# A change to a kernel

A Trainium2 kernel in raw Bass. Each change is traced through the code before it is run; then its result is given, and at the end why.

## The inputs

From the reference program:

~~~python
kernel_name = 'mk_adj_resnorm_d2_adj_r2_7e97f9'
_drawn_inputs = setup_inputs
def setup_inputs(seed: int=0):
    np.random.seed(seed)
    _w = jnp.asarray
    def _rec_inputs():
        import jax
        import jax.numpy as jnp
        _gk = jax.random.key(seed)
        x = -0.000929 + 1 * jax.random.normal(jax.random.fold_in(_gk, 1), (8192, 64), jnp.float32)
        _w = (1.0 + jnp.arange(8192, dtype=jnp.float32)) ** (-0.5)
        _w = _w / _w.mean()
        _pij = jnp.clip(0.000244141 * _w[:, None] * _w[None, :], 0.0, 1.0)
        _a = jax.random.uniform(jax.random.fold_in(_gk, 2), (8192, 8192)) < _pij
        _af = _a.astype(jnp.float32)
        adj = _af
        return (x, adj)
    x, adj = _rec_inputs()
    def _L0_gnn_setup():
        import jax, jax.numpy as jnp
        import numpy as np
        N, D_IN, D_OUT = (8192, 64, 64)
        AVG_DEG = 32.0
        L2_EPS = 1e-12
        key = jax.random.key(seed)
        kx, ka, kw, kb = jax.random.split(key, 4)
        X = jax.random.normal(kx, (N, D_IN), dtype=jnp.float32)
        adj = (jax.random.uniform(ka, (N, N)) < AVG_DEG / N).astype(jnp.float32)
        bound = 1.0 / np.sqrt(2 * D_IN)
        W = jax.random.uniform(kw, (2 * D_IN, D_OUT), dtype=jnp.float32, minval=-bound, maxval=bound)
        b = jax.random.uniform(kb, (D_OUT,), dtype=jnp.float32, minval=-bound, maxval=bound)
        return {'X': X, 'adj': adj, 'W': W, 'b': b}
    _L0_gnn_all = _L0_gnn_setup()
    _L0_gnn_in = {k: v for k, v in _L0_gnn_all.items() if k in ('W', 'b')}
    del _L0_gnn_all
    def _L1_gnn_setup():
        import jax, jax.numpy as jnp
        import numpy as np
        HOP = 2
        N = 8192
        HIDDEN = 64
        key = jax.random.key(seed)
        k1, k2, k3 = jax.random.split(key, 3)
        user_embs = jax.random.normal(k1, (N, HIDDEN), dtype=jnp.float32)
        adj = jax.random.uniform(k2, (N, N), dtype=jnp.float32)
        limit = float(np.sqrt(6.0 / (2 * HIDDEN + HIDDEN)))
        W = jax.random.uniform(k3, (HOP, 2 * HIDDEN, HIDDEN), dtype=jnp.float32, minval=-limit, maxval=limit)
        return {'user_embs': user_embs, 'adj': adj, 'W': W}
    _L1_gnn_all = _L1_gnn_setup()
    _L1_gnn_in = {k: v for k, v in _L1_gnn_all.items() if k in ('W',)}
    del _L1_gnn_all
    return {'x': x, 'adj': adj, 'L0_gnn_W': _L0_gnn_in['W'], 'L0_gnn_b': _L0_gnn_in['b'], 'L1_gnn_W': _L1_gnn_in['W']}
def setup_inputs(seed=0):
    import zlib
    import numpy as np
    out = dict(_drawn_inputs(seed))
    spreads = {}
    factors = {}
    for name, (base, spread) in spreads.items():
        noise = np.random.default_rng([zlib.crc32(name.encode()), seed]).standard_normal(out[name].shape)
        drawn = base * np.exp(spread * noise) if base else spread * noise
        out[name] = jnp.asarray(drawn.astype(out[name].dtype))
    for name, factor in factors.items():
        out[name] = (out[name] * factor).astype(out[name].dtype)
    return out
~~~

## The kernel

This version passes the check below. Parts that the changes do not touch are left out, as marked.

~~~python
from contextlib import ExitStack
import concourse.bass as bass
from concourse import mybir
ALU = mybir.AluOpType
ACT = mybir.ActivationFunctionType
AX = mybir.AxisListType
F32 = mybir.dt.float32
BF16 = mybir.dt.bfloat16
F8 = mybir.dt.float8e4
U8 = mybir.dt.uint8
U32 = mybir.dt.uint32
P = 128
N = 8192
D = 64
BLK = 1024
NB = N // BLK
TB = BLK // P
HALF = BLK // 2
QH = TB // 2
NW = BLK // 16
STEPS = 2 * NB
ALL = STEPS * NB
PAIRS = NB // 2
TWO_A = NB * (NB + 1)
XHI, XMID, XLO, YLO, YHI, YMID, PARTS = 0, 64, 128, 192, 256, 320, 384
GROUPS = 3
ORDER_LOW = [7, 6, 5, 4, 3, 2, 1, 0]
ORDER_HIGH = [7, 0, 1, 2, 6, 5, 4, 3]
ORDER_LAST = [7, 0, 1, 2, 3, 4, 5, 6]
LARGE_SLOT = [4] + [(I + 2) % 4 for I in range(1, NB)]
SMALL_SLOT = [5, 1, 2, 0]
USES_1, USES_2 = 6, 4
LN_EPS = 1e-5
L2_EPS = 1e-12
def gnn_kernel(nc, x, adj, w0, b0, w1, out):
# ... lines 36 to 38 left out
    with ExitStack() as ctx:
        def sb(name, shape, dt):
            return ctx.enter_context(nc.sbuf_tensor(name, shape, dt))
        def psum(name, shape, dt):
            return ctx.enter_context(nc.psum_tensor(name, shape, dt))
        def sem(name):
            return ctx.enter_context(nc.semaphore(name))
        packed = sb("packed", [P, NB * NB * 2 * TB * NW], U8)
        raw = sb("raw", [P, 4, 2 * BLK], F32)
        marks = sb("marks", [P, 2, QH, BLK], F8)
        planes = sb("planes", [P, 2, TB, HALF], F8)
        feats = sb("feats", [P, N // P, PARTS], BF16)
        zpart = sb("zpart", [P, NB, TB * D], F32)
        agg = [sb(f"agg{g}", [P, BLK], F32) for g in range(GROUPS)]
        featT = sb("featT", [D, BLK], F32)
# ... lines 54 to 56 left out
        sq = agg[0][:, 0:TB * D]
        rest = agg[1][:, 0:TB * D]
        xin = agg[2][:, 0:TB * D]
        nonzero = sb("nonzero", [P, NB * TB, NB], F32)
# ... lines 61 to 64 left out
        PLANES, MARKS = 4, 5
# ... lines 66 to 73 left out
        bias = sb("bias", [P, D], F32)
# ... lines 75 to 82 left out
        rdeg = sb("rdeg", [P, TB], F32)
        mean = sb("mean", [P, TB], F32)
        stat = sb("stat", [P, TB], F32)
        root = sb("root", [P, TB], F32)
# ... lines 87 to 96 left out
        ps_epi = psum("ps_epi", [P, HALF], F32)
        banks = [ps_epi, ps_pack]
        consts = sem("consts")
# ... lines 100 to 103 left out
        raw_landed = [sem(f"raw_landed{u}") for u in range(4)]
        marked = sem("marked")
        counted = sem("counted")
        pack_done = sem("pack_done")
# ... lines 108 to 113 left out
        x_ready = sem("x_ready")
        x1_ready = sem("x1_ready")
# ... lines 116 to 118 left out
        epi_filled = sem("epi_filled")
        epi_drained = sem("epi_drained")
        chain = sem("chain")
        stat_ready = sem("stat_ready")
        root_ready = sem("root_ready")
        y_ready = sem("y_ready")
# ... lines 125 to 147 left out
        def pass_wait(eng):
            eng.sem_inc(passed, 1)
        def tiles(ap):
            return ap.rearrange("p (t d) -> p t d", d=D)
        def spread(ap):
            return ap.unsqueeze(2).to_broadcast([P, TB, D])
        def part(J, col):
            return feats[:, bass.ds(J * TB, TB), col:col + D]
        def bytes_of(J, I, h):
            width = TB * NW
            return packed[:, bass.ds(((J * NB + I) * 2 + h) * width, width)]
        def words_of(J, I, h):
            width = TB * NW
            ap = packed[:, bass.ds(((J * NB + I) * 2 + h) * width, width)].bitcast(U32)
            return ap.rearrange("p (a n) -> p a n", a=TB)
        def at_one(J):
            return J * STEPS
        def at_two(jj):
            return jj * (jj + 1) + ALL
        def at_three(m):
            return m * 18 + (ALL + TWO_A)
        C1, C2A, C2B = 30, 2, 8
        EPI_2 = USES_1 * NB
        CH_2A = C1 * NB
        CH_2B = CH_2A + C2A * NB
        BITS = 1 + 2 * QH
        CONSTS = 4
        WEIGHTS = 16 * 15
        GC = [22, 5, 12]
        CHECK = 6
        NT = N // P
        CHUNKS = N // BLK
        g_base = [3, 3 + GC[0] * NT, 3 + (GC[0] + GC[1]) * NT]
        def unless_binary(eng):
            eng.wait_ge(checked, CHECK)
            return eng.value_load(wrong_int[:, :], min_val=0, max_val=1 << 24)
        block = ctx.enter_context(nc.Block())
        @block.sync
        def _(sp):
            def load_step(J, I, n, first):
                for u in range(4):
                    if not first:
                        sp.wait_ge(counted, 4 * n + (u - 3))
                        pass_wait(sp)
                    sp.dma_start(raw[:, u, :].rearrange("p (q c) -> p q c", q=2),
                                 adj_t[J, I, :, 2 * u:2 * u + 2, :]).then_inc(raw_landed[u], 16)
            def load_block(J, order, first=False):
                for k, I in enumerate(order):
                    load_step(J, I, J * NB + k, first and k == 0)
                    if k == 5:
                        if not first:
                            sp.wait_ge(src_read, J)
                        sp.dma_start(tiles(src[:, :]), x_t[J]).then_inc(src_landed, 16)
            load_block(0, ORDER_LOW, first=True)
            with sp.Fori(1, 4) as J:
                load_block(J, ORDER_LOW)
            with sp.Fori(4, NB - 1) as J:
                load_block(J, ORDER_HIGH)
            load_block(NB - 1, ORDER_LAST)
            with sp.Fori(0, PAIRS) as m:
                for n, J in enumerate((7 - m, m)):
                    sp.wait_ge(out_ready, m * 2 + (n + 1))
                    pass_wait(sp)
                    sp.dma_start(out_t[J], tiles(result[n])).then_inc(out_stored[n], 16)
            for n in range(2):
                sp.wait_ge(out_stored[n], 16 * PAIRS)
            with sp.If(unless_binary(sp) > 0):
                sp.wait_ge(product_done, ALL + TWO_A + NB * (NB + 1))
                sp.sem_inc(stored, 16)
                sp.dma_start(features[0][:, :, 0:D], x.rearrange("(t p) d -> p t d", p=P)).then_inc(x_landed, 16)
                for L in range(3):
                    with sp.Fori(0, NT) as J:
                        m = J + L * NT
                        for c in range(CHUNKS):
                            sp.wait_ge(turned_chunk, m * CHUNKS + (c + 1))
                            pass_wait(sp)
                            sp.dma_start(raw[:, c % 2, 0:BLK], adj[bass.ds(J * P, P), c * BLK:(c + 1) * BLK]
                                         ).then_inc(chunk_landed[c % 2], 16)
                        if L == 2:
                            sp.wait_ge(steps, J * GC[2] + (g_base[2] + GC[2]))
                            pass_wait(sp)
                            sp.dma_start(out[bass.ds(J * P, P), :], z[:, 0:D]).then_inc(stored, 16)
                sp.wait_ge(stored, 16 * (NT + 1))
        @block.scalar
        def _(act):
# ... lines 233 to 242 left out
            ]:
                act.dma_start(dst, src_ap).then_inc(weights_landed, 16)
            def count_block(J, order):
                for k, I in enumerate(order):
                    for u in range(4):
                        act.wait_ge(marked, J * 4 * NB + (4 * k + u + 1))
                        for q in range(2):
                            words = raw[:, u, q * BLK:(q + 1) * BLK]
                            ins = act.activation(words, words.bitcast(U32), ACT.Sign,
                                                 accum_out=nonzero[:, bass.ds(J * TB + (2 * u + q), 1), I])
                        ins.then_inc(counted, 1)
            with act.Fori(0, 4) as J:
                count_block(J, ORDER_LOW)
            with act.Fori(4, NB - 1) as J:
                count_block(J, ORDER_HIGH)
            count_block(NB - 1, ORDER_LAST)
            def save_turned(b):
                for half in range(2):
                    act.wait_ge(epi_filled, b * USES_2 + (EPI_2 + 1 + half))
                    act.activation(featT[:, half * HALF:(half + 1) * HALF], banks[half][0:D, :],
                                   ACT.Copy).then_inc(turn_saved, 1)
            def save_sums(b, done, groups):
                act.wait_ge(epi_filled, b * USES_2 + EPI_2)
                pass_wait(act)
                for h in range(2):
                    act.wait_ge(product_done, done + (h - 1))
                    for g in groups:
                        ins = act.activation(agg[g][:, h * HALF:(h + 1) * HALF], acc[g][:, h, :], ACT.Copy,
                                             scale=0.5)
                    ins.then_inc(acc_saved, 1)
            def take_tanh(b, ap):
                act.wait_ge(weigh_read, b * 2 + 2)
                act.activation(ap, ap, ACT.Tanh).then_inc(tanh_done, 1)
            act.wait_ge(x1_ready, NB)
            save_turned(0)
            save_sums(0, at_two(1), [1, 2])
# ... lines 279 to 300 left out
        def _(pool):
# ... lines 302 to 312 left out
            def split_feats(J, ap, col, lo, count, base, done, rest=rest):
                pool.tensor_copy(part(J, col), tiles(ap)).then_inc(split, 1)
                pool.wait_ge(split, count * 4 + (base + 1))
                pass_wait(pool)
                pool.tensor_tensor(tiles(rest), tiles(ap), part(J, col), ALU.subtract).then_inc(split, 1)
                pool.wait_ge(split, count * 4 + (base + 2))
                pool.tensor_copy(part(J, col + D), tiles(rest)).then_inc(split, 1)
                pool.wait_ge(split, count * 4 + (base + 3))
                pass_wait(pool)
                pool.tensor_tensor(part(J, lo), tiles(rest), part(J, col + D), ALU.subtract).then_inc(split, 1)
                pool.wait_ge(split, count * 4 + (base + 4))
                pool.sem_inc(done, 1)
            def power(n):
                pool.wait_ge(stat_ready, n)
                pool.tensor_tensor(root[:, :], stat[:, :], minus_half[:, :], ALU.pow).then_inc(root_ready, 1)
            for k, I in enumerate(ORDER_LOW):
                if k > 0:
                    pool.dma_start(tiles(xin), x_t[I]).then_inc(xin_landed, 16)
                pool.wait_ge(xin_landed, 16 * (k + 1))
                split_feats(I, xin, XHI, XLO, k, 0, x_ready)
            pool.memset(feats[:, :, YHI:YHI + 2 * D], 0.0).then_inc(consts, 1)
            pool.memset(minus_half[:, :], -0.5).then_inc(consts, 1)
            pool.memset(ident[:, :], 0.0).then_inc(consts, 1)
            pool.wait_ge(consts, 3)
            pool.affine_select(out=ident[:, :], in_=ident[:, :], compare_op=ALU.not_equal, fill=1.0,
                               base=0, pattern=[[-1, P]], channel_multiplier=1).then_inc(consts, 1)
            def epilogue_one(J):
                power(J * 2 + 1)
                power(J * 2 + 2)
                pool.wait_ge(y_ready, J + 1)
                split_feats(J, z[:, :], YHI, YLO, J, 4 * NB, x1_ready)
            with pool.Fori(0, NB - 1) as J:
# ... lines 345 to 348 left out
            def add_parts(J, into, hi, mid, lo, n, done):
                pool.tensor_tensor(tiles(into), part(J, hi), part(J, mid), ALU.add).then_inc(summed, 1)
                pool.wait_ge(summed, n)
                pass_wait(pool)
                pool.tensor_tensor(tiles(into), tiles(into), part(J, lo), ALU.add).then_inc(done, 1)
            def split_x2(b):
                pool.wait_ge(tanh_done, b + 1)
                pass_wait(pool)
                split_feats(7 - b, z[:, :], XHI, XLO, b, 8 * NB, x2_ready, rest=rest_x2)
            def src_free(b):
                pool.wait_ge(epi_filled, b * USES_2 + (EPI_2 - 2))
                pass_wait(pool)
            add_parts(7, src[:, :], YHI, YMID, YLO, 1, own_ready)
# ... lines 362 to 368 left out
            def sum_x1(m, n):
                add_parts((7 - m, m)[n], x1_sum[n], YHI, YMID, YLO, m * 4 + (NB + 3 + (0, 1)[n]), x1_sum_ready)
            def pair_three(m, last=False):
                src_free(m * 2 + (NB + 1))
                add_parts(m, src[:, :], XHI, XMID, XLO, m * 4 + (NB + 2), own_ready)
                pool.wait_ge(x1_used, m * 2)
                pass_wait(pool)
                sum_x1(m, 0)
                sum_x1(m, 1)
                power(m * 2 + (2 * NB + 1))
                if not last:
                    src_free(m * 2 + (NB + 2))
                    add_parts(6 - m, src[:, :], XHI, XMID, XLO, m * 4 + (NB + 5), own_ready)
                power(m * 2 + (2 * NB + 2))
# ... lines 383 to 385 left out
            with pool.If(unless_binary(pool) > 0):
                def general_power(value):
                    pool.wait_ge(steps, value)
                    pool.tensor_tensor(root[:, 0:1], stat[:, 0:1], minus_half[:, 0:1], ALU.pow).then_inc(rooted, 1)
                with pool.Fori(0, NT) as J:
                    general_power(J * GC[0] + (g_base[0] + 12))
# ... lines 392 to 395 left out
        def _(pe):
            def pack(J, s):
                h = s % 2
                pe.wait_ge(marked, J * (2 * STEPS) + (2 * s + 2))
                if not (isinstance(J, int) and s == 0):
                    pe.wait_ge(pack_saved, J * STEPS + s)
                pe.wait_ge(bits_ready, BITS)
                pass_wait(pe)
                for a in range(TB):
                    for q in range(QH):
                        mm = pe.matmul(ps_pack[:, a * NW:(a + 1) * NW], marks[:, h, q, a * P:(a + 1) * P],
                                       pow2[:, q, :], start=q == 0, stop=q == QH - 1)
                mm.then_inc(pack_done, 1)
            def multiply(I, h, groups, start, moving=planes, stationary=None, opens=()):
                pass_wait(pe)
                for a in range(TB):
                    for g in groups:
                        own = feats[:, I * TB + a, g * P:(g + 1) * P] if stationary is None else stationary(a, g)
                        mm = pe.matmul(acc[g][:, h, :], own, moving[:, h, a, :],
                                       start=(start or g in opens) and a == 0, stop=a == TB - 1,
                                       skip_group_check=True)
                return mm
            def turn(half, bank):
                pe.wait_ge(consts, CONSTS)
                pass_wait(pe)
                for t in range(4):
                    tile = 4 * half + t
                    mm = pe.transpose(bank[0:D, t * P:(t + 1) * P], src[:, tile * D:(tile + 1) * D],
                                      ident[:, :])
                mm.then_inc(epi_filled, 1)
            def weigh(bank, first_tile, count, products, width):
                pe.wait_ge(weights_landed, WEIGHTS)
                pass_wait(pe)
                for t in range(count):
                    rows = slice((first_tile + t) * P, (first_tile + t + 1) * P)
                    for n, (lhs, w, col) in enumerate(products):
                        at = t * width + col
                        mm = pe.matmul(bank[:, at:at + w.shape[1]], lhs[:, rows], w, start=n == 0,
                                       stop=n == len(products) - 1, skip_group_check=True)
                mm.then_inc(epi_filled, 1)
            own = featT[:, :]
            ONE = [(own, w_self[:, :], 0), (agg[0], w_a0[:, :], 0), (agg[1], w_a1[:, :], 0), (agg[2], w_y[:, :], D)]
            TWO = [(agg[1], w_b1[:, :], 0), (agg[2], w_y[:, :], 0), (own, w_y_self[:, :], 0), (agg[0], w_x2[:, :], D)]
            THREE = [(agg[0], w_x2[:, :], 0), (agg[1][0:D, :], w_x2[0:D, :], 0), (own, w_x2_self[:, :], 0)]
            def epilogue_one(J, piece):
                base = J * USES_1
                if piece == 0:
                    pe.wait_ge(src_landed, J * 16 + 16)
                if piece == 2:
                    pe.wait_ge(acc_saved, J * 2 + 2)
                pe.wait_ge(epi_drained, base + piece)
                if piece < 2:
                    turn(piece, ps_epi)
                else:
                    weigh(ps_epi, 2 * (piece - 2), 2, ONE, 3 * D)
            def block_one(J, order, first=False, last=False):
                opening = 1 if order[1] == 0 else 0
                for s in range(STEPS):
                    k, h = divmod(s, 2)
                    I = order[k]
                    if not (last and s == STEPS - 1):
                        pack(J, s + 1)
                    pe.wait_ge(planes_ready, J * STEPS + (s + 1))
                    if k == 0 and not first:
                        pe.wait_ge(acc_saved, J * 2 + (h - 1))
                    if k == 0 and h == 0 and first:
                        pe.wait_ge(lo_zeroed, 1)
                    pe.wait_ge(x_ready, k + 1 if first else NB)
                    least, most = (1, 3) if order is ORDER_LOW else (4, 6) if order is ORDER_HIGH else (7, 7)
                    if first or (least <= I and most <= I and k > 0):
                        groups = range(2)
                    elif k == 0:
                        groups = range(3 if opening == 0 else 2)
                        if opening == 0:
                            pe.wait_ge(consts, CONSTS)
                    elif I < least:
                        pe.wait_ge(x1_ready, I + 1)
                        groups = range(3)
                    else:
                        with pe.If(J > I):
                            pe.wait_ge(x1_ready, I + 1)
                            multiply(I, h, [2], False)
                        groups = range(2)
                    multiply(I, h, groups, k == 0, opens=[2] if k == opening else []).then_inc(product_done, 1)
                    if not first and s < 4:
                        epilogue_one(J - 1, s + 2)
                    if s >= STEPS - 2:
                        epilogue_one(J, s - (STEPS - 2))
# ... lines 484 to 492 left out
            pe.wait_ge(pack_saved, ALL)
            pe.wait_ge(counted, 2 * ALL)
            pe.wait_ge(checked, 3)
            pe.matmul(ps_pack[0:1, 0:ALL], ones[:, :], packsum[:, :], start=True, stop=False)
# ... lines 497 to 500 left out
            def turn_block(b):
                pe.wait_ge(own_ready, b + 1)
                for half in range(2):
                    if not isinstance(b, int) or b > 0:
                        pe.wait_ge(weigh_read, b * 2 + (half - 1))
                    turn(half, banks[half])
            def weigh_block(b, products, width):
                pe.wait_ge(acc_saved, b * 2 + (2 * NB + 2))
                pe.wait_ge(turn_saved, b * 2 + 2)
                for half in range(2):
                    weigh(banks[half], 4 * half, 4, products, width)
            def diagonal(jj, h):
                pe.wait_ge(planes_ready, at_two(jj) + (h + 1))
                pe.wait_ge(staged, jj + 1)
                pe.wait_ge(acc_saved, jj * 2 + (2 * NB - 1 + h))
                multiply(None, h, [1, 2], True,
                         stationary=lambda a, g: stage[:, a, (g - 1) * P:g * P]).then_inc(product_done, 1)
            pe.wait_ge(x2_ready, 1)
            diagonal(0, 0)
            diagonal(0, 1)
            pe.wait_ge(epi_drained, USES_1 * NB)
            pe.wait_ge(checked, 4)
            turn_block(0)
            with pe.Fori(1, NB) as jj:
# ... lines 525 to 527 left out
                for I in range(NB - 1, 0, -1):
                    with pe.If(jj > 7 - I):
                        for h in range(2):
                            pe.wait_ge(planes_ready, at_two(jj) + (2 * (7 - I) + h + 3))
                            pe.wait_ge(x2_ready, 9 - I)
                            multiply(I, h, range(3), False, slot[(7 - I) % 4],
                                     opens=[0] if I == NB - 1 else []).then_inc(product_done, 1)
                    if I == NB - 1:
                        turn_block(jj)
            def lower(done, I, h, where, b=None):
                pe.wait_ge(planes_ready, done + 1)
                if b is not None:
                    pe.wait_ge(acc_saved, b * 2 + (2 * NB - 1 + h))
                pe.wait_ge(x2_ready, NB + 1 if I == 0 else NB)
                multiply(I, h, range(2), b is not None, slot[where]).then_inc(product_done, 1)
            def pair_three(m, first=False):
                b = m * 2 + NB
                at = at_three(m)
# ... lines 546 to 572 left out
            with pe.If(unless_binary(pe) > 0):
# ... lines 574 to 576 left out
                for L in range(3):
                    with pe.Fori(0, NT) as J:
# ... lines 579 to 603 left out
                        pass_wait(pe)
                        if L == 0:
                            pe.matmul(acc[1][:, 0, 0:3 * D], featT[:, P:2 * P], w_self[:, :], start=True, stop=True)
                            pe.matmul(acc[1][:, 0, 0:D], featT[:, 0:P], w_a0[0:D, :], start=False, stop=True,
                                      skip_group_check=True).then_inc(small_done, 1)
                        else:
                            w, w_own = (w_y, w_y_self) if L == 1 else (w_x2, w_x2_self)
                            pe.matmul(acc[1][:, 0, 0:D], featT[:, P:2 * P], w_own[:, :], start=True, stop=False)
                            pe.matmul(acc[1][:, 0, 0:D], featT[:, 0:P], w[0:D, :], start=False,
                                      stop=True).then_inc(small_done, 1)
        @block.vector
        def _(dve):
            def mark(J, s, first=False):
                k, h = divmod(s, 2)
                for u in (2 * h, 2 * h + 1):
                    dve.wait_ge(raw_landed[u], J * (16 * NB) + 16 * (k + 1))
                    if not first:
                        dve.wait_ge(pack_done, J * STEPS + (s - 1))
                    out_ap = marks[:, h, 2 * (u % 2):2 * (u % 2) + 2, :].rearrange("p q c -> p (q c)")
                    dve.tensor_scalar(out_ap.bitcast(U8), raw[:, u, :], 1.0, 64.0, ALU.is_equal,
                                      ALU.mult).then_inc(marked, 1)
            def save_pack(J, s, I):
                dve.wait_ge(pack_done, J * STEPS + (s + 1))
                dve.tensor_scalar(bytes_of(J, I, s % 2), ps_pack[:, :], 1.0, None, ALU.mult, ALU.add,
                                  accum_out=packsum[:, bass.ds((J * NB + I) * 2 + s % 2, 1)]).then_inc(pack_saved, 1)
            def expand(J, I, h, used, wide=None):
                if used is not None:
                    dve.wait_ge(product_done, used)
                    pass_wait(dve)
                words = words_of(J, I, h)
                wide = planes[:, h, :, :].bitcast(U32) if wide is None else wide
                for bit in range(8):
                    shift, op = (6 - bit, ALU.logical_shift_left) if bit < 7 else (1, ALU.logical_shift_right)
                    ins = dve.tensor_scalar(wide[:, :, bit * NW // 4:(bit + 1) * NW // 4], words, shift,
                                            0x40404040, op, ALU.bitwise_and)
                ins.then_inc(planes_ready, 1)
            def save_acc(h, done, groups):
                dve.wait_ge(product_done, done)
                pass_wait(dve)
                for g in groups:
                    ins = dve.tensor_scalar(agg[g][:, h * HALF:(h + 1) * HALF], acc[g][:, h, :], 0.5, None, ALU.mult)
                ins.then_inc(acc_saved, 1)
            class Chain:
                def __init__(self, base, count=0):
                    self.base, self.count = base, count
                def wait(self):
                    dve.wait_ge(chain, self.base + self.count)
                    pass_wait(dve)
                def step(self, ins):
                    ins.then_inc(chain, 1)
                    self.count += 1
            def turned(c, use, half):
                dve.wait_ge(epi_filled, use + 1)
                pass_wait(dve)
                c.step(dve.tensor_copy(featT[:, half * HALF:(half + 1) * HALF], ps_epi[0:D, :]))
                c.wait()
                dve.sem_inc(epi_drained, 1)
            def layernorm(c, z=z[:, :]):
                c.wait()
                c.step(dve.tensor_reduce(mean[:, :], tiles(z), AX.X, ALU.add))
                c.wait()
                c.step(dve.tensor_scalar(mean[:, :], mean[:, :], -1.0 / D, None, ALU.mult))
                c.wait()
                c.step(dve.tensor_tensor(tiles(z), tiles(z), spread(mean[:, :]), ALU.add))
            def variance(c, z=z[:, :], sq=sq):
                c.wait()
                c.step(dve.tensor_tensor(sq, z, z, ALU.mult))
                c.wait()
                c.step(dve.tensor_reduce(stat[:, :], tiles(sq), AX.X, ALU.add))
                c.wait()
                c.step(dve.tensor_scalar(stat[:, :], stat[:, :], 1.0 / D, LN_EPS, ALU.mult, ALU.add))
                c.wait()
                dve.sem_inc(stat_ready, 1)
            def scale(c, root_count, z=z[:, :]):
                dve.wait_ge(root_ready, root_count)
                c.step(dve.tensor_tensor(tiles(z), tiles(z), spread(root[:, :]), ALU.mult))
                c.wait()
            def epilogue_one(J, piece):
                base = J * USES_1
                if piece < 4:
                    if piece == 0:
                        c = Chain(J * C1, 2)
                        dve.wait_ge(counted, J * (4 * NB) + 4 * NB)
                        c.step(dve.tensor_reduce(rdeg[:, :], nonzero[:, bass.ds(J * TB, TB), :], AX.X, ALU.add))
                        c.wait()
                        c.step(dve.tensor_scalar(rdeg[:, :], rdeg[:, :], 1.0, 1.0, ALU.add, ALU.max))
                        c.wait()
                        c.step(dve.reciprocal(rdeg[:, :], rdeg[:, :]))
                    c = Chain(J * C1, 5 + 3 * piece)
                    c.wait()
                    dve.wait_ge(epi_filled, base + (3 + piece))
                    cols = slice(2 * piece * D, (2 * piece + 2) * D)
                    ps = ps_epi[:, 0:6 * D].rearrange("p (t c) -> p t c", t=2)
                    c.step(dve.tensor_copy(tiles(zpart[:, J, cols]), ps[:, :, D:2 * D]))
                    c.step(dve.tensor_tensor(tiles(z[:, cols]), ps[:, :, 0:D],
                                             rdeg[:, 2 * piece:2 * piece + 2].unsqueeze(2).to_broadcast([P, 2, D]),
                                             ALU.mult))
                    c.wait()
                    c.step(dve.tensor_tensor(tiles(z[:, cols]), tiles(z[:, cols]), ps[:, :, 2 * D:3 * D], ALU.add))
                    c.wait()
                    dve.sem_inc(epi_drained, 1)
                elif piece == 4:
                    c = Chain(J * C1, 17)
                    c.step(dve.tensor_tensor(tiles(z[:, :]), tiles(z[:, :]),
                                             bias[:, :].unsqueeze(1).to_broadcast([P, TB, D]), ALU.add))
                    c.wait()
                    c.step(dve.scalar_tensor_tensor(sq, z[:, :], 0.0, z[:, :], ALU.max, ALU.mult))
                    c.wait()
                    c.step(dve.tensor_reduce(stat[:, :], tiles(sq), AX.X, ALU.add))
                    c.wait()
                    c.step(dve.tensor_scalar(stat[:, :], stat[:, :], L2_EPS ** 2, None, ALU.max))
                    c.wait()
                    dve.sem_inc(stat_ready, 1)
                elif piece == 5:
                    c = Chain(J * C1, 21)
                    dve.wait_ge(root_ready, J * 2 + 1)
                    c.step(dve.scalar_tensor_tensor(tiles(z[:, :]), tiles(z[:, :]), 0.0, spread(root[:, :]),
                                                    ALU.max, ALU.mult))
                    c.wait()
                    c.step(dve.tensor_tensor(z[:, :], z[:, :], src[:, :], ALU.add))
                    c.wait()
                    dve.sem_inc(src_read, 1)
                    layernorm(c)
                elif piece == 6:
                    variance(Chain(J * C1, 26))
                else:
                    c = Chain(J * C1, 29)
                    scale(c, J * 2 + 2)
                    dve.sem_inc(y_ready, 1)
            def block_one(J, order, first=False, last=False):
                for s in range(STEPS):
                    k, h = divmod(s, 2)
                    nxt = (order + [7])[(s + 1) // 2]
                    if not (last and s + 1 >= STEPS):
                        save_pack(J, s + 1, nxt) if s + 1 < STEPS else save_pack(J + 1, 0, nxt)
                        dve.wait_ge(pack_saved, J * STEPS + (s + 2))
                        over = s + 1 >= STEPS
                        expand(J + 1 if over else J, nxt, (s + 1) % 2, None if first and s == 0 else J * STEPS + s)
                    if not (last and s + 2 >= STEPS):
                        mark(J, s + 2)
                    if not first:
                        if s < 8:
                            epilogue_one(J - 1, s)
                    if k == NB - 1:
                        dve.wait_ge(x_ready, NB) if first else dve.wait_ge(x1_ready, J)
                        if first and h == 0:
                            dve.memset(agg[2][:, :], 0.0)
                        save_acc(h, J * STEPS + (s + 1), range(2 if first else 3))
                        turned(Chain(J * C1, h), J * USES_1 + h, h)
            dve.memset(feats[:, :, YLO:YLO + D], 0.0).then_inc(lo_zeroed, 1)
            mark(0, 0, first=True)
            mark(0, 1, first=True)
            save_pack(0, 0, 7)
            dve.wait_ge(pack_saved, 1)
            expand(0, 7, 0, None)
            block_one(0, ORDER_LOW, first=True)
            dve.memset(ones[:, :], 1.0).then_inc(checked, 1)
            dve.tensor_reduce(worth[:, :], pow2[:, :, :], AX.X, ALU.add).then_inc(checked, 1)
            dve.wait_ge(checked, 2)
            dve.tensor_scalar(worth[:, :], worth[:, :], -2.0, None, ALU.mult).then_inc(checked, 1)
            with dve.Fori(1, 4) as J:
                block_one(J, ORDER_LOW)
            with dve.Fori(4, NB - 1) as J:
                block_one(J, ORDER_HIGH)
            block_one(NB - 1, ORDER_LAST, last=True)
            for piece in range(8):
                epilogue_one(NB - 1, piece)
            dve.wait_ge(sums_ready, 1)
            dve.tensor_reduce(wrong[:, :], ps_pack[0:1, 0:ALL], AX.X, ALU.max,
                              apply_absolute_value=True).then_inc(checked, 1)
            dve.wait_ge(checked, 4)
            dve.tensor_copy(wrong_int[:, :], wrong[:, :]).then_inc(checked, 1)
            dve.wait_ge(checked, 5)
            dve.sem_inc(checked, 1)
            slot32 = [ap.bitcast(U32) for ap in slot]
            ring32 = ring.bitcast(U32)
            def stage_block(jj):
                dve.tensor_copy(stage[:, :, :], feats[:, bass.ds((7 - jj) * TB, TB), XLO:PARTS]).then_inc(staged, 1)
            def weighed(b, half):
                dve.wait_ge(epi_filled, b * USES_2 + (EPI_2 + 3 + half))
                pass_wait(dve)
                return slice(4 * half * D, (4 * half + 4) * D)
            def weighed_two(jj):
                J = 7 - jj
                dve.wait_ge(x2_ready, jj + 1)
                for half in range(2):
                    cols = weighed(jj, half)
                    ps = banks[half][:, :].rearrange("p (t c) -> p t c", t=4)
                    dve.tensor_tensor(tiles(z[:, cols]), ps[:, :, 0:D], tiles(zpart[:, J, cols]),
                                      ALU.add).then_inc(chain, 1)
                    dve.wait_ge(chain, jj * C2A + (CH_2A + 1 + half))
                    pass_wait(dve)
                    dve.tensor_copy(tiles(zpart[:, J, cols]), ps[:, :, D:2 * D]).then_inc(weigh_read, 1)
            dve.wait_ge(x1_ready, NB)
            dve.wait_ge(x2_ready, 1)
            dve.wait_ge(counted, 2 * ALL)
            dve.memset(agg[0][:, :], 0.0)
            stage_block(0)
            for h in range(2):
                expand(7, 7, h, ALL - 1 + h)
            with dve.Fori(1, NB) as jj:
                J = 7 - jj
# ... lines 806 to 818 left out
            def expand_three(J, I, n, where):
                for h in range(2):
                    expand(J, I, h, n + (h - 5), slot32[where][:, h])
            def weighed_three(m, n):
                J = (7 - m, m)[n]
                dve.wait_ge(out_stored[n], m * 16)
                pass_wait(dve)
                for half in range(2):
                    cols = weighed(m * 2 + (NB + n), half)
                    dve.tensor_tensor(result[n][:, cols], banks[half][:, 0:4 * D], zpart[:, J, cols],
                                      ALU.add).then_inc(weigh_read, 1)
            def finish_three(m, n):
                b = m * 2 + n
                c = Chain(b * C2B + CH_2B)
                dve.wait_ge(x1_sum_ready, b + 1)
                dve.wait_ge(tanh_done, b + (NB + 1))
                c.step(dve.tensor_tensor(result[n], result[n], x1_sum[n], ALU.add))
                layernorm(c, result[n])
                dve.sem_inc(x1_used, 1)
                variance(c, result[n], sq_out)
                scale(c, b + (2 * NB + 1), result[n])
                dve.sem_inc(out_ready, 1)
            def pair_three(m, first=False):
                at = at_three(m)
                for I in (1, 2):
# ... lines 844 to 873 left out
            with dve.If(unless_binary(dve) > 0):
# ... lines 875 to 880 left out
                class General:
                    def __init__(self, base):
                        self.base, self.count = base, 0
                    def step(self, ins):
                        ins.then_inc(steps, 1)
                        self.count += 1
                        dve.wait_ge(steps, self.base + self.count)
                        pass_wait(dve)
                zt, own, square = z[:, 0:D], src[:, 0:D], agg[2][:, 0:D]
                def general_norm(g, powers):
                    g.step(dve.tensor_reduce(mean[:, 0:1], zt, AX.X, ALU.add))
                    g.step(dve.tensor_scalar(mean[:, 0:1], mean[:, 0:1], -1.0 / D, None, ALU.mult))
                    g.step(dve.tensor_scalar(zt, zt, mean[:, 0:1], None, ALU.add))
                    g.step(dve.tensor_tensor(square, zt, zt, ALU.mult))
                    g.step(dve.tensor_reduce(stat[:, 0:1], square, AX.X, ALU.add))
                    g.step(dve.tensor_scalar(stat[:, 0:1], stat[:, 0:1], 1.0 / D, LN_EPS, ALU.mult, ALU.add))
                    dve.wait_ge(rooted, powers)
                    pass_wait(dve)
                    g.step(dve.tensor_scalar(zt, zt, root[:, 0:1], None, ALU.mult))
# ... lines 900 to 949 left out
def kernel(x, adj, L0_gnn_W, L0_gnn_b, L1_gnn_W):
    import numpy as np
    import concourse.bacc as bacc
    from concourse.bass_utils import run_bass_kernel_spmd
    nc = bacc.Bacc("TRN2", target_bir_lowering=False, num_devices=1)
    given = {"x": x, "adj": adj, "L0_gnn_W": L0_gnn_W, "L0_gnn_b": L0_gnn_b, "L1_gnn_W": L1_gnn_W}
    arrays = {f"in_{name}": np.ascontiguousarray(a) for name, a in given.items()}
    ins = [nc.dram_tensor(name, a.shape, mybir.dt.from_np(a.dtype), kind="ExternalInput").ap()
           for name, a in arrays.items()]
    out = nc.dram_tensor("out", (N, D), F32, kind="ExternalOutput").ap()
    gnn_kernel(nc, *ins, out)
    return run_bass_kernel_spmd(nc, [arrays], core_ids=[0]).results[0]["out"]
~~~

## The check

Each version is built for the chip and then run in the instruction-level simulator with its race detector on. The run must end, and the outputs must be finite and agree with the reference within bounds. A version can fail by a data race, a semaphore race, a deadlock, NaN or inf, wrong values, a read of memory that it has not written, or a refusal by the build. The simulator fills memory that was never written with NaN and refuses most reads of bytes that still belong to an earlier tile.

## Change 1, to the kernel above

~~~diff
--- before.py
+++ after.py
@@ -166,7 +166,7 @@
             return jj * (jj + 1) + ALL
         def at_three(m):
             return m * 18 + (ALL + TWO_A)
-        C1, C2A, C2B = 30, 2, 8
+        C1, C2A, C2B = 17, 2, 8
         EPI_2 = USES_1 * NB
         CH_2A = C1 * NB
         CH_2B = CH_2A + C2A * NB
@@ -449,7 +449,7 @@
                 else:
                     weigh(ps_epi, 2 * (piece - 2), 2, ONE, 3 * D)
             def block_one(J, order, first=False, last=False):
-                opening = 1 if order[1] == 0 else 0
+                opening = NB - 1 if first else 1 if order[1] == 0 else 0
                 for s in range(STEPS):
                     k, h = divmod(s, 2)
                     I = order[k]
@@ -462,12 +462,11 @@
                         pe.wait_ge(lo_zeroed, 1)
                     pe.wait_ge(x_ready, k + 1 if first else NB)
                     least, most = (1, 3) if order is ORDER_LOW else (4, 6) if order is ORDER_HIGH else (7, 7)
-                    if first or (least <= I and most <= I and k > 0):
+                    if k == opening and (first or k == 0):
+                        pe.wait_ge(consts, CONSTS)
+                        groups = range(3)
+                    elif first or most <= I:
                         groups = range(2)
-                    elif k == 0:
-                        groups = range(3 if opening == 0 else 2)
-                        if opening == 0:
-                            pe.wait_ge(consts, CONSTS)
                     elif I < least:
                         pe.wait_ge(x1_ready, I + 1)
                         groups = range(3)
@@ -613,15 +612,15 @@
                                       stop=True).then_inc(small_done, 1)
         @block.vector
         def _(dve):
-            def mark(J, s, first=False):
+            def mark(J, s, part, first=False):
                 k, h = divmod(s, 2)
-                for u in (2 * h, 2 * h + 1):
-                    dve.wait_ge(raw_landed[u], J * (16 * NB) + 16 * (k + 1))
-                    if not first:
-                        dve.wait_ge(pack_done, J * STEPS + (s - 1))
-                    out_ap = marks[:, h, 2 * (u % 2):2 * (u % 2) + 2, :].rearrange("p q c -> p (q c)")
-                    dve.tensor_scalar(out_ap.bitcast(U8), raw[:, u, :], 1.0, 64.0, ALU.is_equal,
-                                      ALU.mult).then_inc(marked, 1)
+                u = 2 * h + part
+                dve.wait_ge(raw_landed[u], J * (16 * NB) + 16 * (k + 1))
+                if not first:
+                    dve.wait_ge(pack_done, J * STEPS + (s - 1))
+                out_ap = marks[:, h, 2 * part:2 * part + 2, :].rearrange("p q c -> p (q c)")
+                dve.tensor_scalar(out_ap.bitcast(U8), raw[:, u, :], 1.0, 64.0, ALU.is_equal,
+                                  ALU.mult).then_inc(marked, 1)
             def save_pack(J, s, I):
                 dve.wait_ge(pack_done, J * STEPS + (s + 1))
                 dve.tensor_scalar(bytes_of(J, I, s % 2), ps_pack[:, :], 1.0, None, ALU.mult, ALU.add,
@@ -652,12 +651,6 @@
                 def step(self, ins):
                     ins.then_inc(chain, 1)
                     self.count += 1
-            def turned(c, use, half):
-                dve.wait_ge(epi_filled, use + 1)
-                pass_wait(dve)
-                c.step(dve.tensor_copy(featT[:, half * HALF:(half + 1) * HALF], ps_epi[0:D, :]))
-                c.wait()
-                dve.sem_inc(epi_drained, 1)
             def layernorm(c, z=z[:, :]):
                 c.wait()
                 c.step(dve.tensor_reduce(mean[:, :], tiles(z), AX.X, ALU.add))
@@ -678,81 +671,101 @@
                 dve.wait_ge(root_ready, root_count)
                 c.step(dve.tensor_tensor(tiles(z), tiles(z), spread(root[:, :]), ALU.mult))
                 c.wait()
-            def epilogue_one(J, piece):
-                base = J * USES_1
-                if piece < 4:
-                    if piece == 0:
-                        c = Chain(J * C1, 2)
-                        dve.wait_ge(counted, J * (4 * NB) + 4 * NB)
-                        c.step(dve.tensor_reduce(rdeg[:, :], nonzero[:, bass.ds(J * TB, TB), :], AX.X, ALU.add))
-                        c.wait()
-                        c.step(dve.tensor_scalar(rdeg[:, :], rdeg[:, :], 1.0, 1.0, ALU.add, ALU.max))
-                        c.wait()
-                        c.step(dve.reciprocal(rdeg[:, :], rdeg[:, :]))
-                    c = Chain(J * C1, 5 + 3 * piece)
+            def save_turned(J, half):
+                dve.wait_ge(epi_filled, J * USES_1 + (half + 1))
+                dve.tensor_copy(featT[:, half * HALF:(half + 1) * HALF], ps_epi[0:D, :]).then_inc(epi_drained, 1)
+            def degrees(J):
+                c = Chain(J * C1)
+                dve.wait_ge(counted, J * (4 * NB) + 4 * NB)
+                c.step(dve.tensor_reduce(rdeg[:, :], nonzero[:, bass.ds(J * TB, TB), :], AX.X, ALU.add))
+                c.wait()
+                c.step(dve.tensor_scalar(rdeg[:, :], rdeg[:, :], 1.0, 1.0, ALU.add, ALU.max))
+                c.wait()
+                c.step(dve.reciprocal(rdeg[:, :], rdeg[:, :]))
+                c.wait()
+            def weighed_one(J, pair):
+                c = Chain(J * C1, 3 + pair)
+                dve.wait_ge(epi_filled, J * USES_1 + (3 + pair))
+                cols = slice(2 * pair * D, (2 * pair + 2) * D)
+                ps = ps_epi[:, 0:6 * D].rearrange("p (t c) -> p t c", t=2)
+                dve.tensor_copy(tiles(zpart[:, J, cols]), ps[:, :, D:2 * D])
+                c.step(dve.tensor_tensor(tiles(z[:, cols]), ps[:, :, 0:D],
+                                         rdeg[:, 2 * pair:2 * pair + 2].unsqueeze(2).to_broadcast([P, 2, D]),
+                                         ALU.mult))
+                c.wait()
+                dve.tensor_tensor(tiles(z[:, cols]), tiles(z[:, cols]), ps[:, :, 2 * D:3 * D],
+                                  ALU.add).then_inc(epi_drained, 1)
+            def finish_one(J, n):
+                zt, sqt = tiles(z[:, :]), tiles(sq)
+                c = Chain(J * C1, 7 + n if n < 4 else 6 + n)
+                if n == 0:
+                    dve.wait_ge(epi_drained, J * USES_1 + USES_1)
+                elif n in (4, 12):
+                    dve.wait_ge(root_ready, J * 2 + (1 if n == 4 else 2))
+                else:
                     c.wait()
-                    dve.wait_ge(epi_filled, base + (3 + piece))
-                    cols = slice(2 * piece * D, (2 * piece + 2) * D)
-                    ps = ps_epi[:, 0:6 * D].rearrange("p (t c) -> p t c", t=2)
-                    c.step(dve.tensor_copy(tiles(zpart[:, J, cols]), ps[:, :, D:2 * D]))
-                    c.step(dve.tensor_tensor(tiles(z[:, cols]), ps[:, :, 0:D],
-                                             rdeg[:, 2 * piece:2 * piece + 2].unsqueeze(2).to_broadcast([P, 2, D]),
-                                             ALU.mult))
-                    c.wait()
-                    c.step(dve.tensor_tensor(tiles(z[:, cols]), tiles(z[:, cols]), ps[:, :, 2 * D:3 * D], ALU.add))
-                    c.wait()
-                    dve.sem_inc(epi_drained, 1)
-                elif piece == 4:
-                    c = Chain(J * C1, 17)
-                    c.step(dve.tensor_tensor(tiles(z[:, :]), tiles(z[:, :]),
-                                             bias[:, :].unsqueeze(1).to_broadcast([P, TB, D]), ALU.add))
-                    c.wait()
+                if n == 0:
+                    c.step(dve.tensor_tensor(zt, zt, bias[:, :].unsqueeze(1).to_broadcast([P, TB, D]), ALU.add))
+                elif n == 1:
                     c.step(dve.scalar_tensor_tensor(sq, z[:, :], 0.0, z[:, :], ALU.max, ALU.mult))
-                    c.wait()
-                    c.step(dve.tensor_reduce(stat[:, :], tiles(sq), AX.X, ALU.add))
-                    c.wait()
-                    c.step(dve.tensor_scalar(stat[:, :], stat[:, :], L2_EPS ** 2, None, ALU.max))
-                    c.wait()
-                    dve.sem_inc(stat_ready, 1)
-                elif piece == 5:
-                    c = Chain(J * C1, 21)
-                    dve.wait_ge(root_ready, J * 2 + 1)
-                    c.step(dve.scalar_tensor_tensor(tiles(z[:, :]), tiles(z[:, :]), 0.0, spread(root[:, :]),
-                                                    ALU.max, ALU.mult))
-                    c.wait()
+                elif n == 2:
+                    c.step(dve.tensor_reduce(stat[:, :], sqt, AX.X, ALU.add))
+                elif n == 3:
+                    dve.tensor_scalar(stat[:, :], stat[:, :], L2_EPS ** 2, None, ALU.max).then_inc(stat_ready, 1)
+                elif n == 4:
+                    c.step(dve.scalar_tensor_tensor(zt, zt, 0.0, spread(root[:, :]), ALU.max, ALU.mult))
+                elif n == 5:
                     c.step(dve.tensor_tensor(z[:, :], z[:, :], src[:, :], ALU.add))
-                    c.wait()
+                elif n == 6:
                     dve.sem_inc(src_read, 1)
-                    layernorm(c)
-                elif piece == 6:
-                    variance(Chain(J * C1, 26))
+                    c.step(dve.tensor_reduce(mean[:, :], zt, AX.X, ALU.add))
+                elif n == 7:
+                    c.step(dve.tensor_scalar(mean[:, :], mean[:, :], -1.0 / D, None, ALU.mult))
+                elif n == 8:
+                    c.step(dve.tensor_tensor(zt, zt, spread(mean[:, :]), ALU.add))
+                elif n == 9:
+                    c.step(dve.tensor_tensor(sq, z[:, :], z[:, :], ALU.mult))
+                elif n == 10:
+                    c.step(dve.tensor_reduce(stat[:, :], sqt, AX.X, ALU.add))
+                elif n == 11:
+                    dve.tensor_scalar(stat[:, :], stat[:, :], 1.0 / D, LN_EPS, ALU.mult,
+                                      ALU.add).then_inc(stat_ready, 1)
                 else:
-                    c = Chain(J * C1, 29)
-                    scale(c, J * 2 + 2)
-                    dve.sem_inc(y_ready, 1)
+                    dve.tensor_tensor(zt, zt, spread(root[:, :]), ALU.mult).then_inc(y_ready, 1)
+            def save_block(J, h):
+                save_acc(h, J * STEPS + (STEPS - 1 + h), range(3))
+                save_turned(J, h)
             def block_one(J, order, first=False, last=False):
                 for s in range(STEPS):
-                    k, h = divmod(s, 2)
                     nxt = (order + [7])[(s + 1) // 2]
-                    if not (last and s + 1 >= STEPS):
-                        save_pack(J, s + 1, nxt) if s + 1 < STEPS else save_pack(J + 1, 0, nxt)
+                    more = not (last and s + 1 >= STEPS)
+                    over = s + 1 >= STEPS
+                    late = 3 * (s - 5)
+                    if more:
+                        save_pack(J, s + 1, nxt) if not over else save_pack(J + 1, 0, nxt)
+                    if s == 0 and not first:
+                        save_block(J - 1, 1)
+                    if s == STEPS - 1:
+                        dve.wait_ge(x_ready, NB) if first else dve.wait_ge(x1_ready, J)
+                        save_block(J, 0)
+                    if more:
                         dve.wait_ge(pack_saved, J * STEPS + (s + 2))
-                        over = s + 1 >= STEPS
                         expand(J + 1 if over else J, nxt, (s + 1) % 2, None if first and s == 0 else J * STEPS + s)
-                    if not (last and s + 2 >= STEPS):
-                        mark(J, s + 2)
-                    if not first:
-                        if s < 8:
-                            epilogue_one(J - 1, s)
-                    if k == NB - 1:
-                        dve.wait_ge(x_ready, NB) if first else dve.wait_ge(x1_ready, J)
-                        if first and h == 0:
-                            dve.memset(agg[2][:, :], 0.0)
-                        save_acc(h, J * STEPS + (s + 1), range(2 if first else 3))
-                        turned(Chain(J * C1, h), J * USES_1 + h, h)
+                    if not first and s == 0:
+                        degrees(J - 1)
+                    if not first and 1 <= s < 5:
+                        weighed_one(J - 1, s - 1)
+                    for part in range(2):
+                        if not first and 0 <= late + part < 13:
+                            finish_one(J - 1, late + part)
+                        if not (last and s + 2 >= STEPS):
+                            mark(J, s + 2, part)
+                    if not first and 0 <= late + 2 < 13:
+                        finish_one(J - 1, late + 2)
             dve.memset(feats[:, :, YLO:YLO + D], 0.0).then_inc(lo_zeroed, 1)
-            mark(0, 0, first=True)
-            mark(0, 1, first=True)
+            for s in range(2):
+                for part in range(2):
+                    mark(0, s, part, first=True)
             save_pack(0, 0, 7)
             dve.wait_ge(pack_saved, 1)
             expand(0, 7, 0, None)
@@ -766,8 +779,12 @@
             with dve.Fori(4, NB - 1) as J:
                 block_one(J, ORDER_HIGH)
             block_one(NB - 1, ORDER_LAST, last=True)
-            for piece in range(8):
-                epilogue_one(NB - 1, piece)
+            save_block(NB - 1, 1)
+            degrees(NB - 1)
+            for pair in range(4):
+                weighed_one(NB - 1, pair)
+            for n in range(13):
+                finish_one(NB - 1, n)
             dve.wait_ge(sums_ready, 1)
             dve.tensor_reduce(wrong[:, :], ps_pack[0:1, 0:ALL], AX.X, ALU.max,
                               apply_absolute_value=True).then_inc(checked, 1)
~~~

### Trace

1. The hunks, in order.
   - `C1` goes from 30 to 17: `chain` bases, `CH_2A`, `CH_2B`.
   - PE `block_one`: `opening` is 7 for the first block; the group choice is rewritten. Touches `acc[2]`, `consts`, `feats` Y columns.
   - `mark` does one `u` per call: `raw`, `marks`, `marked`.
   - `turned` is removed; `save_turned` writes `featT` and increments `epi_drained` on completion.
   - DVE `epilogue_one` becomes `degrees`, `weighed_one`, `finish_one` (13 parts): `rdeg`, `zpart`, `z`, `sq`, `stat`, `root`, `mean`, `chain`, `stat_ready`, `src_read`, `y_ready`.
   - `block_one` on DVE: `save_block(J, 0)` at s=15, `save_block(J-1, 1)` at s=0 of the next block; the `agg[2]` memset goes.
   - The tail runs block 7's remaining pieces in straight line.

2. `C1`: `degrees` steps 3, `weighed_one` 4×1, `finish_one` n=0,1,2 steps 3, n=4..10 steps 7; n=3, 11 and 12 step none. The total is 17. The bases are 7,8,9 for n=0..2, 10 for n=3 (7+3), 10 for n=4 (6+4), then 11..16 for n=5..10, and 17 for n=11. Each wait therefore names the count left by the preceding step. Eight blocks give 136 = `CH_2A`, so the later chain starts at the right value.

3. Group choice. The old test was `least <= I and most <= I and k > 0`, which amounts to I ≥ most and k > 0. For ORDER_LOW with J=1..3, k=0 (I=7) takes three groups after `consts`; I=6..3 take two; I=2,1 reach the `pe.If(J > I)` branch; I=0 takes three. For ORDER_HIGH, k=0 has I=7 ≥ 6, so two groups; k=1 (I=0 < 4) takes three with `opens=[2]`; I=6 two; I=5,4 conditional. ORDER_LAST has I=7 two, the rest three. All of this matches the old selection outside block 0.

4. Block 0: does `acc[2]` hold defined data? At k=7, `opening = NB - 1`, so `groups = range(3)` and `opens=[2]`: `start` holds for group 2 at a=0, in both h. Each h writes 512 fp32 columns, one whole bank, and the remaining a accumulate. The stationary is `feats` columns 256..383, that is YHI and YMID, zeroed by pool's first `consts` increment, and `pe.wait_ge(consts, CONSTS)` waits for all four. The sum is exact zero, which replaces the memset. Could pool already have put x1 there? That needs `y_ready` 1, which DVE issues in block 1 after waiting for `product_done` 16. Closed.

5. Block 0: `agg[2]` is `xin` and `agg[1]` is `rest`, both in pool's use. `dve.wait_ge(x_ready, NB)` stands before `save_block(0, 0)`, and `save_block(0, 1)` follows it in the queue. In later blocks `x1_ready` ≥ J before `save_block(J, 0)` covers pool's use of `rest` and its reads of `z`.

6. Deferred save, middle trip J=2 into 3. PE at s=15 does `pack(2, 16)`, whose marks come from DVE s=14, then product 15, then turn piece 1, which needs `epi_drained` 13. DVE at s=15 saves pack 48, then waits `product_done` 47 and `epi_filled` 13, both set at PE s=14, and its `save_turned` gives 13. It then expands step 48 after `product_done` 47, and marks step 17. PE block 3, s=0: `pack(3, 1)` needs those marks; product 0 needs `acc_saved` 5, given by the first half save. DVE s=0 then saves pack 49 and waits `product_done` 48 and `epi_filled` 14, both already reachable; it gives `acc_saved` 6 and `epi_drained` 14. PE piece 2 needs exactly these. There is no cycle.

7. Bank conflict? `save_block(J, 0)` reads `acc[g][:, 0, :]` while PE fills `acc[g][:, 1, :]`. `save_block(J-1, 1)` reads h=1 while PE writes h=0; PE's s=1 product waits `acc_saved` J*2. Each h is 512 fp32, a bank of its own, and the Trainium skill's PSUM page allows different banks together. `ps_epi` is rewritten only after `pe.wait_ge(epi_drained, base + piece)`.

8. `weighed_one`: the `zpart` copy carries no increment. Does PE overwrite its source early? The copy is followed by a chained op, then `c.wait()`, then the op that increments `epi_drained`. The Trainium skill's PSUM page states that VectorE's queue is strict FIFO, so the chain count comes from an op behind the copy. The second op reads the first's `z` after that wait. Pieces 2..5 on PE come at s=0..3 and the pairs on DVE at s=1..4: `epi_filled` base+3..base+6 are met in step, and each drain releases the next. `rdeg` is covered by the final `c.wait()` in `degrees`.

9. `finish_one` hazards. The Vector page warns that DRAIN alone does not make same-engine reads safe, so each read needs a semaphore. n=0 waits `epi_drained` J*6+6: two turned saves plus four pairs make six per block. n=1..3 wait the chain. n=3 increments `stat_ready` on completion, pool's `power` writes `root`, and n=4 waits `root_ready` 2J+1. `z` from n=0 was waited for at n=1. n=5..11 wait the chain one by one. n=12 waits `root_ready` 2J+2, and n=11's wait already covered n=10; `z` from n=8 was waited for at n=9. `stat` is rewritten at n=10 only after pool's first power finished. Pool overwrites `root` after n=11, when n=4 is long done. `sq` lies in `agg[0]`; PE's last read precedes `epi_filled` base+6.

10. Part schedule: s=5 runs 0,1,2; s=6 3,4,5; s=7 6,7,8; s=8 9,10,11; s=9 12. At s=4, `late` is -3 and nothing runs; at s=10 it is 15. All 13 run once, in order.

11. Later `src_read` (s=7) and `y_ready` (s=9): deadlock? SP stops at the `src` load after raw step k=5. DVE at s=7 has used marks only through s=8 (k=4), so the read arrives. The earliest PE need for the newest x1 is ORDER_HIGH J=6, I=5, or ORDER_LOW J=3, I=2, both at k=5, s=10. PE issues `pack(J, 11)` before that wait, and DVE's s=9 n=12 needs nothing from PE's step-10 product. ORDER_LAST's I=6 comes at s=14. Closed.

12. `mark`: parts go u=0,1 then 2,3, so `marked` counts match ACT's 4k+u+1 and PE's 2s+2. The wait on `pack_done` still protects the `marks` half.

13. Semaphore order: every `epi_drained` increment but block 7's last is answered by a PE wait before the next can be caused, and `stat_ready` increments are separated by `root_ready`. `featT` is written by `save_turned` only after the prior block's weighs were drained; PE piece 2 waits base+2, set by completions.

14. `save_turned` drops a `pass_wait`. That call only increments `passed`; the wait itself stays. The Trainium skill does not say that such an increment is needed, and `mark` has the same shape of register wait before an op.

15. Tail: block 7 s=15 saves h=0, then `save_block(7, 1)` waits `product_done` 128 and `epi_filled` 44. PE's remaining pieces after the last block lie in lines left out; the changed DVE waits need the same six fills per block. pair_three is partly left out, but its chain bases follow `C1`.

16. The riskiest new access is the block-0 read of `acc[2]` without the memset, closed by `opens=[2] if k == opening` behind the `consts` wait. Next is the late half save, closed by `acc_saved` J*2. No fault remains in the printed lines; the forecast is a pass.

Verdict before the run: it passes the check (chance of passing: 90 in 100).

### Result

The version passed the check.

## Why change 1 passed

A near version failed with a data race:

~~~text
RaceCondition: Single-core race (core 0)
READ(rdeg) without proper synchronization with prior op WRITE(rdeg) which is DVE instruction #423, but this READ is only synchronized with DVE instructions through #410.
Prior Instruction I-10389 : DVE TensorReduce out=[dt.float32@rdeg_set:[[8, 128], [1, 8]]] in=[dt.float32@nonzero_set:R[DVE_tmp_10396][[512, 128], [8, 8], [1, 8]]] op=AluOpType.add axis=AxisListType.X  update:S[chain]++1
[cut]
~~~

From that version to this one:

~~~diff
--- before.py
+++ after.py
@@ -167,5 +167,5 @@
         def at_three(m):
             return m * 18 + (ALL + TWO_A)
-        C1, C2A, C2B = 14, 2, 8
+        C1, C2A, C2B = 17, 2, 8
         EPI_2 = USES_1 * NB
         CH_2A = C1 * NB
~~~

The easiest place to break is the shared `chain` count. The change cuts the chained steps per block, so `C1` must equal the new number exactly: 3 in `degrees`, 4 in `weighed_one`, 10 in `finish_one` (n=0,1,2 and 4..10), together 17. Each `Chain(J * C1, ...)` wait names an absolute value, so `C1, C2A, C2B = 17, 2, 8` makes block J start where block J-1 ended.

The near version differs only in `C1` = 14. For J=0 every wait is right. For J=1 the first `c.wait()` in `degrees` asks for 15, but block 0 has already left `chain` at 17, so the wait holds nothing back. The message shows this: the write of `rdeg` is the TensorReduce with `update:S[chain]++1`, DVE #423, while the read is synchronized only through #410. The reader is likely the next `tensor_scalar` on `rdeg`. The register-based address on `nonzero` shows that this is a loop body.

With 17, that wait asks for 18, which only the reduce itself can give. The rule comes from the code's absolute counts; that DRAIN alone does not make a read after a write on the same engine safe is stated by the Trainium skill's Vector page, and the message agrees.

The trace in hindsight. The forecast was right. Step 2 decided it: its sum of 17 and its bases recount correctly, and they are what the near version violates.

One step makes a needless exception. Step 13 says "every `epi_drained` increment but block 7's last is answered by a PE wait"; that last one brings the count to 48, and `pe.wait_ge(epi_drained, USES_1 * NB)` waits for 48.

Step 7 rested on the left-out declaration of `acc`, and step 15 on left-out PE lines. The pass settles for the simulator the dropped `pass_wait` of step 14, the unchained `zpart` copy of step 8 and the absence of a deadlock in steps 6 and 11. Behaviour on the chip is not run.

To carry over. When a change alters how many instructions increment a semaphore waited on by absolute values per block, recount the increments and compare them with the stride constant; a stride that is too small lets waits from the second block on be met by old increments.
